# A change to a kernel

A Trainium2 kernel in raw Bass. Each change is traced through the code before it is run; then its result is given, and at the end why.

## The inputs

From the reference program:

~~~python
kernel_name = 'mk_decoder_postln_d1_seqx_r4_37e981'
~~~

The reference program's inputs, by name, type and shape:

~~~text
x: float32 [16, 128, 256]
ctx_512: float32 [16, 128, 128]
itok_BxS2xS_0_7: int32 [16, 128, 128]
L0_attn_W_q: float32 [512, 256]
L0_attn_W_k: float32 [512, 256]
L0_attn_W_v: float32 [256, 256]
L0_attn_W_alpha_w: float32 [512, 256]
L0_attn_W_alpha_b: float32 [512]
L0_attn_W_o: float32 [256, 256]
L0_xattn_proj_in: float32 [8, 512, 256]
L0_xattn_proj_out: float32 [8, 256, 512]
L0_ffn_w1_w: float32 [1024, 256]
L0_ffn_w1_s: float32 [1024]
L0_ffn_w2_w: float32 [1024, 256]
L0_ffn_w2_s: float32 [1024]
L0_ffn_h1_w: float32 [1024, 1024]
L0_ffn_h1_s: float32 [1024]
L0_ffn_h2_w: float32 [1024, 1024]
L0_ffn_h2_s: float32 [1024]
L0_ffn_w3_w: float32 [256, 1024]
L0_ffn_w3_s: float32 [256]
~~~

## The kernel

This version passes the check below. Parts that the changes do not touch are left out, as marked.

~~~python
import math
from contextlib import ExitStack
import numpy as np
import concourse.bass as bass
from concourse import mybir
F32 = mybir.dt.float32
F32R = mybir.dt.float32r
I32 = mybir.dt.int32
ALU = mybir.AluOpType
ACT = mybir.ActivationFunctionType
AX_X = mybir.AxisListType.X
RMAX = bass.bass_isa.ReduceOp.max
P = 128
B, S, D = 16, 128, 256
H, DH = 8, 64
HD = H * DH
E, DX = 8, 512
F = 1024
DC, XC, FC = D // P, DX // P, F // P
J = 4
G = B // J
N = J * S
# ... lines 23 to 30 left out
PIECES = WF // PIECE
assert S == P and B * H == P and WF % PIECE == 0 and PIECES == 2 * (2 * 8 + 6)
def decoder_kernel(nc, x, xT, wproj, wo, alpha_b, ctx, itok, wx, wffn, ffn_s, w3_s, out):
    with ExitStack() as stack:
# ... lines 35 to 45 left out
        def sem(name):
            return stack.enter_context(nc.semaphore(name))
# ... lines 48 to 54 left out
        gates, ident, scales, neq = small("gates", [B, E]), small("ident", [P]), small("scales", [4, FC]), small("neq", [PIECES])
        expert_no = small("expert_no", [E])
        bn, mv, var_eps = small("bn", [J, 6]), small("mv", [J, 2]), small("var_eps", [J])
# ... lines 58 to 84 left out
        bT, aT, mT, decT, betT, eT, rT, BT, AT, B_tok, val = (
# ... lines 86 to 92 left out
        decay = at("decay", o_w + 71680, [J, H * S])
# ... lines 94 to 96 left out
        xn = at("xn", o_w + 24576, [J, D])
# ... lines 98 to 106 left out
        xf_hi, xf_wide = both("xf_hi", o_xh, [DC, N])
        xf_lo = at_r("xf_lo", o_xh + 4096, [DC, N])
# ... lines 109 to 118 left out
        bank = [stack.enter_context(nc.psum_tensor(f"bank{i}", [P, 512], F32)) for i in range(8)]
# ... lines 120 to 142 left out
        s_al_out = sem("al_out")
        s_v_out = sem("v_out")
# ... lines 145 to 157 left out
        s_A_ok = sem("A_ok")
        s_B_T = sem("B_T")
        s_BtokOK = sem("BtokOK")
# ... lines 161 to 164 left out
        s_flag_ok = sem("flag_ok")
        s_attn_ready = sem("attn_ready")
        s_fall_v = sem("fall_v")
        s_fall_vin = sem("fall_vin")
        s_fall_step = sem("fall_step")
        s_fall_chain = sem("fall_chain")
        s_fall_r = sem("fall_r")
        s_fall_rin = sem("fall_rin")
# ... lines 173 to 178 stand in the diff
        s_Mlo_ok = sem("Mlo_ok")
        s_vlo_ok = sem("vlo_ok")
        s_y_mm = sem("y_mm")
        s_yhi_ok = sem("yhi_ok")
        s_ylo_ok = sem("ylo_ok")
        s_o_mm = sem("o_mm")
        s_res_ok = sem("res_ok")
        s_bn_tick = sem("bn_tick")
        s_bn_ok = sem("bn_ok")
        s_mv_ok = sem("mv_ok")
        s_ve_ok = sem("ve_ok")
        s_rstd_ok = sem("rstd_ok")
        s_xn_ok = sem("xn_ok")
# ... lines 192 to 199 left out
        s_gated_ok = sem("gated_ok")
# ... lines 201 to 210 left out
        s_f_ve = sem("f_ve")
        s_f_rstd = sem("f_rstd")
        s_f_xn = sem("f_xn")
        s_f_keep = sem("f_keep")
# ... lines 215 to 220 stand in the diff
        s_f_hf = sem("f_hf")
        s_f_hi = sem("f_hi")
        s_f_lo = sem("f_lo")
        s_e_y = sem("e_y")
        s_e_mul = sem("e_mul")
# ... lines 226 to 232 left out
        abc_in = [sem(f"abc_in{j}") for j in range(J)]
# ... lines 234 to 237 left out
        def groups(eng, body, *more):
            with eng.Fori(0, G - 1) as g:
                body(g, False, *more)
            body(G - 1, True, *more)
        def steps(eng, step, *more):
            step(-1, False, True, True, *more)
            with eng.Fori(0, G - 2) as g:
                step(g, True, True, True, *more)
            step(G - 2, True, True, False, *more)
            step(G - 1, True, False, False, *more)
        def pairs_of_experts(eng, body):
# ... lines 249 to 254 stand in the diff
            sp_.dma_start(v_dram.rearrange("b t d -> t b d"), v_sb[:, :, :]).then_inc(s_fall_v, 16)
            sp_.wait_ge(s_fall_v, 16)
            with sp_.Fori(0, S) as t:
                sp_.wait_ge(s_fall_step, t + 1)
                sp_.dma_start(v_now[:, :], v_dram[:, bass.ds(t, 1), :].rearrange("b o d -> b (o d)").unsqueeze(1).to_broadcast([B, H, D])
# ... lines 260 to 263 left out
            with sp_.Fori(0, B) as b:
                sp_.wait_ge(s_fall_sum, b + 1)
                sp_.dma_start(r_heads[:, :, :], r_dram[bass.ds(b * H, H)].rearrange("h t d -> t h d")).then_inc(s_fall_rin, 16)
            sp_.wait_ge(s_fall_sum, B + 1)
# ... lines 268 to 273 stand in the diff
            dve.memset(r_now[:, :], 0.0)
            with dve.Fori(0, S) as t:
                a_t, b_t = AT[:, bass.ds(t, 1)], BT[:, bass.ds(t, 1)]
                dve.wait_ge(s_fall_vin, t * 16 + 16)
                dve.tensor_scalar(n_now[:, :], v_now[:, :], b_t, None, ALU.mult).then_inc(s_fall_step, 1)
                dve.wait_ge(s_fall_step, t + 2)
                dve.scalar_tensor_tensor(out=raw_now[:, :], in0=r_now[:, :], scalar=a_t, in1=n_now[:, :],
                                         op0=ALU.mult, op1=ALU.add)
                dve.scalar_tensor_tensor(out=mx_now[:, :], in0=r_now[:, :], scalar=a_t, in1=n_now[:, :],
                                         op0=ALU.mult, op1=ALU.max)
                dve.scalar_tensor_tensor(out=sg_now[:, :], in0=r_now[:, :], scalar=a_t, in1=n_now[:, :],
                                         op0=ALU.mult, op1=ALU.min).then_inc(s_fall_chain, 1)
                dve.wait_ge(s_fall_chain, t * 4 + 1)
                dve.scalar_tensor_tensor(out=mx_now[:, :], in0=sg_now[:, :], scalar=-1.0, in1=mx_now[:, :],
                                         op0=ALU.mult, op1=ALU.max).then_inc(s_fall_chain, 1)
                dve.wait_ge(s_fall_chain, t * 4 + 2)
                dve.tensor_scalar(sg_now[:, :], raw_now[:, :], 0.0, 2.0, ALU.is_ge, ALU.mult).then_inc(s_fall_chain, 1)
                dve.wait_ge(s_fall_chain, t * 4 + 3)
                dve.scalar_tensor_tensor(out=sg_now[:, :], in0=sg_now[:, :], scalar=1.0, in1=mx_now[:, :],
                                         op0=ALU.subtract, op1=ALU.mult).then_inc(s_fall_chain, 1)
                dve.wait_ge(s_fall_chain, t * 4 + 4)
                dve.wait_ge(s_fall_rin, t * 16 + 16)
                dve.scalar_tensor_tensor(out=r_now[:, :], in0=sg_now[:, :], scalar=EPS, in1=raw_now[:, :],
                                         op0=ALU.mult, op1=ALU.add).then_inc(s_fall_r, 1)
# ... lines 298 to 307 stand in the diff
                c0, n = COLS[name]
                sp_.dma_start(wp_raw[:, :, c0:c0 + n], wproj[:, :, c0:c0 + n]).then_inc(wp_in[i], 16)
                if i == 0:
                    sp_.dma_start(x0T[:, 0:J], xT[:, 0:J]).then_inc(s_x0T_in, 16)
                if i == 2:
                    sp_.dma_start(bias_b[:, :], alpha_b.partition_broadcast(P)).then_inc(s_bias_in, 16)
            for g in range(G):
                a, b = slice(J * g, J * g + J), slice(J * g + J, J * g + 2 * J)
# ... lines 316 to 319 left out
                if g < G - 1:
# ... lines 321 to 328 left out
            sp_.wait_ge(s_A_ok, 1)
            sp_.dma_start(a_dram, AT[:, :]).then_inc(s_A_out, 16)
            sp_.wait_ge(s_flag_ok, 1)
# ... lines 332 to 336 left out
                sp_.nop()
            def decays(g):
                for j in range(J):
# ... lines 340 to 346 stand in the diff
                sp_.dma_start(wx_raw[:, e, IN], wx[bass.ds(expert, 1), :, IN].rearrange("e p w -> p (e w)")).then_inc(wx_in[e][0], 16)
                sp_.wait_ge(s_down_mm, (units + 2) * J)
                sp_.dma_start(wx_raw[:, e, OUT], wx[bass.ds(expert, 1), :, OUT].rearrange("e p w -> p (e w)")).then_inc(wx_in[e][1], 16)
            load_expert(0, 2, 7)
            sp_.wait_ge(s_M_ok, B + J)
            sp_.dma_start(ctx_sb[:, :, :], ctx).then_inc(s_gate_again, 16)
            sp_.dma_start(itok_sb[:, :, :], itok).then_inc(s_gate_again, 16)
            def pair(p, last):
                for u in range(8):
                    if not last or u < 6:
# ... lines 357 to 365 left out
            sp_.wait_ge(s_up_mm, E * G * XC)
            sp_.dma_start(s3_b[:, :], w3_s.partition_broadcast(P)).then_inc(s_s3_in, 16)
# ... lines 368 to 380 left out
        def _(pool):
# ... lines 382 to 395 left out
            def project(g, last):
                for j in range(J):
# ... lines 398 to 400 left out
                    pool.tensor_tensor(qk[:, j % 2], q_sb[:, j % 2], k_sb[:, j % 2], ALU.mult).then_inc(s_qk_ok, 1)
# ... lines 402 to 405 left out
            def expert_low(e, n):
                for c in range(4):
                    pool.wait_ge(s_wxhi_ok, n * 4 + c + 1)
                    a = slice(c * WX // 4, (c + 1) * WX // 4)
                    pool.tensor_tensor(wx_lo[:, e, a], wx_raw[:, e, a], wx_hi[:, e, a].bitcast(F32), ALU.subtract).then_inc(s_wxlo_ok, 1)
            expert_low(0, 0)
            def start(g, j):
                pool.wait_ge(s_M_ok, g * J + j + 1)
                pool.tensor_tensor(decay[:, j].rearrange("p (h s) -> p h s", h=H), ident[:, :].unsqueeze(1).to_broadcast([P, H, S]),
                                   B_tok[:, bass.ds((g * J + j) * H, H)].unsqueeze(2).to_broadcast([P, H, S]),
                                   ALU.mult).then_inc(s_start_ok, 1)
            def halves_v(g):
                for j in range(J):
                    pool.wait_ge(s_vhi_ok, g * J + j + 1)
                    pool.tensor_tensor(vs_lo[:, j], v_sb[:, bass.ds(g * J + j, 1)].rearrange("p o d -> p (o d)"), vs_hi[:, j].bitcast(F32),
                                       ALU.subtract).then_inc(s_vlo_ok, 1)
            def halves_M(g):
                for j in range(J):
                    pool.wait_ge(s_Mhi_ok, g * J + j + 1)
                    pool.tensor_tensor(M_lo[:, j], M_f[:, j], M_hi[:, j].bitcast(F32), ALU.subtract).then_inc(s_Mlo_ok, 1)
            def root(g):
                pool.wait_ge(s_ve_ok, g + 1)
                pool.tensor_tensor(rstd[:, :], var_eps[:, :], neghalf[:, :], ALU.pow).then_inc(s_rstd_ok, 1)
            def step(g, units, back, front):
# ... lines 430 to 447 stand in the diff
            expert_low(0, 2)
            def pair(p, last):
                expert_low(1, p * 2 + 1)
                if not last:
# ... lines 452 to 458 left out
            pool.partition_all_reduce(wide_all[:, :], wide_col[:, :], P, RMAX).then_inc(s_wide_a, 1)
            pool.wait_ge(s_wide_f, 1)
            wide = pool.value_load(wide_flag[0:1, 0:1], min_val=0, max_val=1)
            def ffn(g, last, exact):
                if exact:
                    for n in range(3 * FC):
                        pool.wait_ge(s_f_hi, g * 3 * FC + n + 1)
                        dst, hi = [(ha_lo, ha_hi), (hb_lo, hb_hi), (ha_lo, ha_hi)][n // FC]
                        pool.tensor_tensor(dst[:, n % FC], hf[:, n % 3], hi[:, n % FC].bitcast(F32), ALU.subtract).then_inc(s_f_lo, 1)
# ... lines 468 to 479 left out
        def _(act):
# ... lines 481 to 494 left out
            def project(g, last):
                for j in range(J):
# ... lines 497 to 499 left out
                    act.activation(q_sb[:, r], bank[r * 3][:, :], ACT.Copy).then_inc(s_q_out, 1)
                    act.wait_ge(s_k_mm, t + 1)
                    act.activation(k_sb[:, r], bank[r * 3 + 1][:, :], ACT.Copy).then_inc(s_k_out, 1)
                    act.wait_ge(s_al_out, t + 3)
# ... lines 504 to 509 left out
                    if not last:
# ... lines 511 to 513 left out
                    act.wait_ge(s_v_out, t + 3)
# ... lines 515 to 518 left out
            def expert_high(e, n):
                for c in range(4):
                    if c % 2 == 0:
                        act.wait_ge(wx_in[e][c // 2], n // 2 * 16 + 16 if isinstance(n, int) else (n - e) * 8 + 16)
# ... lines 523 to 528 stand in the diff
            act.activation(decT[:, :], decT[:, :], ACT.Exp).then_inc(s_tab_exp, 1)
            act.activation(betT[:, :], betT[:, :], ACT.Exp).then_inc(s_tab_exp, 1)
            act.wait_ge(s_attn_ready, 1)
            def halves_v(g):
                for j in range(J):
                    act.wait_ge(s_y_mm, g * J + j + 1)
                    act.activation(vs_hi[:, j], v_sb[:, bass.ds(g * J + j, 1)].rearrange("p o d -> p (o d)"), ACT.Copy).then_inc(s_vhi_ok, 1)
            def half_M(g, j):
                act.wait_ge(s_M_ok, g * J + j + 1 + J)
                act.activation(M_hi[:, j], M_f[:, j], ACT.Copy).then_inc(s_Mhi_ok, 1)
            def halves_y(g):
                for j in range(J):
                    act.wait_ge(s_y_mm, g * J + j + 1 + J)
                    act.wait_ge(s_o_mm, g * J + j + 1)
                    act.activation(yT_hi[:, j], bank[4 + j][:, 0:D].rearrange("p (c s) -> p c s", c=DC), ACT.Copy).then_inc(s_yhi_ok, 1)
            def keep_x(g):
                for j in range(J):
                    act.wait_ge(s_xn_ok, g * J + j + 1)
                    act.activation(x_tok[:, bass.ds(g * J + j, 1)].rearrange("p o d -> p (o d)"), xn[:, j], ACT.Copy).then_inc(s_xkeep_ok, 1)
            def halves_x(g):
                for j in range(J):
                    act.wait_ge(s_xT_mm, g * J + j + 1)
                    act.activation(xT_hi[:, :, bass.ds((g * J + j) * S, S)], bank[4 + j][:, 0:D].rearrange("p (c s) -> p c s", c=DC),
                                   ACT.Copy).then_inc(s_xThi_ok, 1)
            def relu(unit, place, c):
                act.wait_ge(s_up_mm, unit * XC + c + 1)
                act.wait_ge(s_down_mm, (unit + 1) * J)
                act.activation(hx_hi[:, place, c], bank[c % 2][:, :], ACT.Relu).then_inc(s_relu_ok, 1)
            def step(g, units, back, front):
                for c in range(XC):
                    if units:
                        relu(g * 2, 0, c)
                    if c == 1 and back:
# ... lines 562 to 573 stand in the diff
                if back:
                    halves_x(g + 1)
                if front:
                    for j in range(2 if units else 0, J):
                        half_M(g + 2, j)
            halves_v(0)
            for j in range(J):
                half_M(0, j)
            steps(act, step)
            expert_high(0, 2)
            def keep(n0):
# ... lines 585 to 590 stand in the diff
                        relu(p * 8 + u, u % 2, c)
                    if u == 1:
                        expert_high(1, p * 2 + 1)
                    if u == 5 and not last:
# ... lines 595 to 609 stand in the diff
                    act.wait_ge(s_f_mm, (g * 3 * FC + n) + 1)
                    if layer == 0:
                        act.wait_ge(s_f_hf, g * FC + m + 3)
                        act.activation(silu[:, m % 2], bank[2 * (m % 4)][:, :], ACT.Silu, scale=scales[:, 0, m:m + 1]).then_inc(s_f_silu, 1)
                    else:
                        b = bank[m % 4]
                        if exact:
                            act.wait_ge(s_f_lo, g * 3 * FC + n + 1)
                            act.activation(hf[:, n % 3], b[:, :], ACT.Gelu, scale=scales[:, 1 + layer, m:m + 1]).then_inc(s_l_out, 1)
                        else:
                            dst = [hb_wide, ha_wide][layer - 1]
                            act.activation(dst[:, m], b[:, :], ACT.Gelu, scale=scales[:, 1 + layer, m:m + 1]).then_inc(s_l_out, 1)
                    if n == 2 * FC - 1 and not last:
# ... lines 623 to 633 stand in the diff
        def _(pe):
            def product(dst, pairs, inc=None):
                for n, (a, b) in enumerate(pairs):
                    mm = pe.matmul(dst, a, b, start=(n == 0), stop=(n == len(pairs) - 1))
                if inc is not None:
                    mm.then_inc(inc, 1)
                return mm
            def three(a_hi, a_lo, b_hi, b_lo):
                return [(a_hi, b_hi), (a_hi, b_lo), (a_lo, b_hi)]
            def project(g, last):
                for j in range(J):
                    t, r = g * J + j, j % 2
                    pe.wait_ge(s_xs_lo_ok, t + 1)
                    for n, name in enumerate("qkav"):
                        c0, cn = COLS[name]
                        pe.wait_ge(s_wp_lo_ok, n + 1)
                        pe.wait_ge((s_q_out, s_k_out, s_al_out, s_v_out)[n], t + 1)
                        dst = bank[6 + r][:, 0:D] if name == "v" else bank[r * 3 + n][:, :]
                        product(dst, [pair for c in range(DC) for pair in three(
# ... lines 653 to 656 left out
            pe.wait_ge(s_sp_ok, B + 2)
            pe.wait_ge(s_b_red, B + 2)
            pe.wait_ge(s_q_out, B + 2)
            pe.wait_ge(s_k_out, B + 2)
            pe.transpose(bank[0][:, 0:P], b_tok[:, :, :].rearrange("p b h -> p (b h)"), ident[:, :]).then_inc(s_ba_T, 1)
            pe.transpose(bank[1][:, 0:P], a_tok[:, :, :].rearrange("p b h -> p (b h)"), ident[:, :]).then_inc(s_ba_T, 1)
            pe.wait_ge(s_chain, 8)
            pe.transpose(bank[2][:, 0:P], BT[:, :], ident[:, :]).then_inc(s_B_T, 1)
            pe.wait_ge(s_extremes_ok, 1)
# ... lines 666 to 671 stand in the diff
                for j in range(J):
                    t = g * J + j
                    pe.wait_ge(s_Mlo_ok, t + 1)
                    pe.wait_ge(s_vlo_ok, t + 1)
                    pe.wait_ge(s_xTlo_ok, t + 1)
                    for c in range(DC):
                        a = slice(c * P, c * P + P)
                        mm = product(bank[4 + j][:, a], three(vs_hi[:, j, a], vs_lo[:, j, a], M_hi[:, j], M_lo[:, j]))
                    mm.then_inc(s_y_mm, 1)
            def projected(g):
                for j in range(J):
                    t = g * J + j
                    pe.wait_ge(s_ylo_ok, t + 1)
                    pe.wait_ge(s_res_ok, t + 1)
                    product(bank[4 + j][:, D:2 * D], [pair for c in range(DC) for pair in three(
                        yT_hi[:, j, c], yT_lo[:, j, c], wo_hi[:, c], wo_lo[:, c])], s_o_mm)
            def turned(g):
                for j in range(J):
                    pe.wait_ge(s_xn_ok, g * J + j + 1)
                    pe.transpose(bank[4 + j][:, 0:P], xn[:, j, 0:P], ident[:, :])
                    pe.transpose(bank[4 + j][:, P:2 * P], xn[:, j, P:2 * P], ident[:, :]).then_inc(s_xT_mm, 1)
            def up(unit, e, g, c, expert):
# ... lines 694 to 699 left out
                a, cols = slice(c * P, c * P + P), bass.ds(g * N, N)
                product(bank[c % 2][:, :], [pair for i in range(DC) for pair in three(
                    wi_hi[:, i, a], wi_lo[:, i, a], xT_hi[:, i, cols], xT_lo[:, i, cols])], s_up_mm)
            def down(unit, place, e, j, expert):
# ... lines 704 to 709 left out
                for c in range(XC):
                    if j == 0:
                        pe.wait_ge(s_hlo_ok, unit * XC + c + 1 + 2)
                    for i, (x_, w_) in enumerate(three(hx_hi[:, place, c, a], hx_lo[:, place, c, a], wo_h[:, c], wo_l[:, c])):
                        mm = pe.matmul(bank[2 + j % 2][:, 0:D], x_, w_, start=(c == 0 and i == 0), stop=(c == XC - 1 and i == 2))
                mm.then_inc(s_down_mm, 1)
            def step(g, units, back, front):
# ... lines 717 to 727 left out
                if back:
                    turned(g + 1)
                if units:
                    for j in range(J):
                        down(g * 2 + 1, 1, 1, j, 1)
            pe.sem_inc(s_y_mm, J)
            pe.sem_inc(s_o_mm, J)
            pe.sem_inc(s_down_mm, 2 * J)
            steps(pe, step)
            def norm2_T(n0):
                for j in range(J):
                    pe.wait_ge(s_f_xn, n0 + j + 1)
                    pe.transpose(bank[4 + j][:, 0:P], xn2[:, j, 0:P], ident[:, :])
                    pe.transpose(bank[4 + j][:, P:2 * P], xn2[:, j, P:2 * P], ident[:, :]).then_inc(s_f_T, 1)
            def pair(p, last):
# ... lines 743 to 751 stand in the diff
            pairs_of_experts(pe, pair)
            pe.wait_ge(s_wide_f, 1)
            wide = pe.value_load(wide_flag[0:1, 0:1], min_val=0, max_val=1)
            W1, W2, H1, H2, W3 = 0, DC * F, 2 * DC * F, 2 * DC * F + FC * F, 2 * DC * F + 2 * FC * F
            def ffn(g, last, exact):
                wf = wf_hi if exact else wf_raw
                x_parts = [xf_hi, xf_lo] if exact else [xf_wide]
                a_parts = [ha_hi, ha_lo] if exact else [ha_wide]
                b_parts = [hb_hi, hb_lo] if exact else [hb_wide]
                pe.wait_ge(s_f_xlo if exact else s_f_xhi, g * J + J)
                for m in range(FC):
                    r = 2 * (m % 4)
                    if m == 2:
                        pe.wait_ge(s_e_mul, g * J + 1)
                    for o, b in ((W1, r), (W2, r + 1)):
                        pe.wait_ge(s_f_hf, g * FC + m + 1)
                        mm = product(bank[b][:, :], [(wf[:, o + c * F + m * P:o + c * F + m * P + P], part[:, c])
                                                     for c in range(DC) for part in x_parts])
                    mm.then_inc(s_f_mm, 1)
                for layer, (o, parts) in enumerate(((H1, a_parts), (H2, b_parts))):
                    for m in range(FC):
                        n = (layer + 1) * FC + m
                        if m < 4:
                            pe.wait_ge(s_f_hf, g * FC + FC - 2 + 4) if layer == 0 else pe.wait_ge(s_l_out, (g * 2 + layer) * FC - 4 + m + 1)
                        else:
                            pe.wait_ge(s_l_out, (g * 2 + layer) * FC + m - 4 + 1)
                        for k in range(FC):
                            if m == 0:
                                if exact:
                                    pe.wait_ge(s_f_lo, g * 3 * FC + layer * FC + k + 4)
                                elif layer == 0:
                                    pe.wait_ge(s_f_hf, g * FC + k + 1 + 4)
                                else:
                                    pe.wait_ge(s_l_out, g * 2 * FC + k + 1)
                            for i, part in enumerate(parts):
                                mm = pe.matmul(bank[m % 4][:, :], wf[:, o + k * F + m * P:o + k * F + m * P + P], part[:, k],
                                               start=(k == 0 and i == 0), stop=(k == FC - 1 and i == len(parts) - 1))
                        mm.then_inc(s_f_mm, 1)
                    if layer == 0 and not last:
                        norm2_T((g + 1) * J)
                if not last:
                    pe.wait_ge(s_f_xlo if exact else s_f_xhi, (g + 2) * J)
                for pair in ((0, 1), (2, 3)):
                    for k in range(FC):
                        if pair[0] == 0:
                            pe.wait_ge(s_f_lo, g * 3 * FC + 2 * FC + k + 4) if exact else pe.wait_ge(s_l_out, g * 2 * FC + FC + k + 1)
                        for j in pair:
                            a = slice(j * S, j * S + S)
                            for i, part in enumerate(a_parts):
                                mm = pe.matmul(bank[4 + j][:, 0:D], part[:, k, a], wf[:, W3 + k * D:W3 + k * D + D],
                                               start=(k == 0 and i == 0), stop=(k == FC - 1 and i == len(a_parts) - 1))
                            if k == FC - 1:
# ... lines 804 to 809 stand in the diff
                groups(pe, ffn, True)
                pe.nop()
        @block.vector
        def _(dve):
            dve.sem_inc(s_al_out, 2)
            dve.sem_inc(s_v_out, 2)
            dve.sem_inc(s_b_red, 2)
# ... lines 817 to 822 stand in the diff
                dve.tensor_tensor(wp_lo[:, :, c0:c0 + cn], wp_raw[:, :, c0:c0 + cn], wp_hi[:, :, c0:c0 + cn].bitcast(F32),
                                  ALU.subtract).then_inc(s_wp_lo_ok, 1)
            dve.wait_ge(s_bias_in, 16)
            dve.wait_ge(s_const_ok, 2)
            def gate(b, e, scratch):
                dve.scalar_tensor_tensor(
                    out=scratch, in0=itok_sb[:, bass.ds(b, 1)].rearrange("p b k -> p (b k)"), scalar=expert_no[:, bass.ds(e, 1)],
                    in1=ctx_sb[:, bass.ds(b, 1)].rearrange("p b k -> p (b k)"), op0=ALU.is_equal, op1=ALU.mult,
                    accum_out=gates[:, bass.ds(b, 1), bass.ds(e, 1)].rearrange("p b e -> p (b e)"))
            def project(g, last):
                for j in range(J):
# ... lines 834 to 836 left out
                    dve.tensor_tensor(al[:, r], bank[r * 3 + 2][:, :], bias_b[:, :], ALU.add).then_inc(s_al_out, 1)
                    dve.wait_ge(s_v_mm, t + 1)
                    dve.tensor_scalar(sgn[:, :], bank[6 + r][:, 0:D], 0.0, 2 * EPS, ALU.is_ge, ALU.mult).then_inc(s_sgn_ok, 1)
                    dve.wait_ge(s_sgn_ok, t + 1)
                    dve.scalar_tensor_tensor(out=v_sb[:, bass.ds(t, 1)].rearrange("p o d -> p (o d)"), in0=sgn[:, :], scalar=EPS,
                                             in1=bank[6 + r][:, 0:D], op0=ALU.subtract, op1=ALU.add).then_inc(s_v_out, 1)
                    dve.wait_ge(s_qk_ok, t + 3)
                    dve.tensor_reduce(b_tok[:, bass.ds(t, 1)].rearrange("p o h -> p (o h)"), qk[:, r].rearrange("p (h d) -> p h d", h=H),
                                      AX_X, ALU.add).then_inc(s_b_red, 1)
# ... lines 846 to 848 left out
                    dve.scalar_tensor_tensor(out=sp[:, r], in0=al[:, r], scalar=0.0, in1=sp[:, r], op0=ALU.max,
                                             op1=ALU.add).then_inc(s_sp_sum, 1)
                    dve.wait_ge(s_sp_sum, t + 1)
                    dve.tensor_reduce(a_tok[:, bass.ds(t, 1)].rearrange("p o h -> p (o h)"), sp[:, r].rearrange("p (h d) -> p h d", h=H),
                                      AX_X, ALU.add).then_inc(s_sp_ok, 1)
# ... lines 854 to 872 left out
            dve.tensor_tensor(wo_lo[:, :, :], wo_raw[:, :, :], wo_hi[:, :, :].bitcast(F32), ALU.subtract).then_inc(s_wo_lo_ok, 1)
# ... lines 874 to 880 left out
            dve.tensor_tensor(AT[:, :], AT[:, :], rT[:, :], ALU.mult).then_inc(s_A_ok, 1)
            dve.tensor_reduce(extremes[:, 2:3], BT[:, :], AX_X, ALU.min)
            dve.wait_ge(s_A_ok, 1)
            dve.tensor_reduce(extremes[:, 0:1], AT[:, :], AX_X, ALU.max).then_inc(s_extremes_ok, 1)
            dve.wait_ge(s_B_T, 1)
            dve.tensor_copy(B_tok[:, :], bank[2][:, 0:S]).then_inc(s_BtokOK, 1)
            dve.wait_ge(s_extremes_T, 1)
            rows = bank[3][0:1, 0:3 * P].rearrange("o (i n) -> o i n", i=3)
            dve.tensor_reduce(extreme[0:1, 0:2], rows[:, 0:2], AX_X, ALU.max)
            link(dve.tensor_reduce(extreme[0:1, 2:3], rows[:, 2], AX_X, ALU.min))
            dve.tensor_scalar(products[0:1, 0:1], extreme[0:1, 0:1], extreme[0:1, 1:2], None, ALU.mult)
            link(dve.tensor_scalar(products[0:1, 1:2], extreme[0:1, 2:3], EPS / 2.02, None, ALU.mult))
            dve.tensor_tensor(flag[0:1, :], products[0:1, 0:1], products[0:1, 1:2], ALU.is_gt).then_inc(s_flag_ok, 1)
            dve.wait_ge(s_flag_ok, 1)
            dve.wait_ge(s_BtokOK, 1)
            stepwise = dve.value_load(flag[0:1, 0:1], min_val=0, max_val=1)
            with dve.If(stepwise > 0):
                step_path(dve)
                dve.nop()
            with dve.Else():
# ... lines 901 to 910 stand in the diff
                for j in range(J):
                    if have is not None:
# ... lines 913 to 918 stand in the diff
                    dve.bn_aggr(mv[:, j], bn[:, j]).then_inc(means, 1)
                dve.wait_ge(means, n0 + J)
                dve.tensor_scalar(var_eps[:, :], mv[:, :, 1], LN_EPS, None, ALU.add).then_inc(var, 1)
            def norm_apply(row, dst, g, root, normed):
                dve.wait_ge(root, g + 1)
# ... lines 924 to 930 stand in the diff
                dve.wait_ge(s_scan_ok, g * J + j + 1 + J)
                dve.tensor_reduce(M_f[:, j], decay[:, j].rearrange("p (h s) -> p s h", h=H), AX_X, ALU.add).then_inc(s_M_ok, 1)
            def halves_y(g):
                for j in range(J):
                    dve.wait_ge(s_yhi_ok, g * J + j + 1)
                    dve.tensor_tensor(yT_lo[:, j], bank[4 + j][:, 0:D].rearrange("p (c s) -> p c s", c=DC), yT_hi[:, j].bitcast(F32),
                                      ALU.subtract).then_inc(s_ylo_ok, 1)
            def group_row(g, j):
                return x_tok[:, bass.ds(g * J + j, 1)].rearrange("p o d -> p (o d)")
            def residual(g):
# ... lines 941 to 947 stand in the diff
                    cols = bass.ds((g * J + j) * S, S)
                    dve.tensor_tensor(xT_lo[:, :, cols], bank[4 + j][:, 0:D].rearrange("p (c s) -> p c s", c=DC),
                                      xT_hi[:, :, cols].bitcast(F32), ALU.subtract).then_inc(s_xTlo_ok, 1)
            def low(unit, place, c):
                dve.wait_ge(s_relu_ok, unit * XC + c + 1)
                dve.scalar_tensor_tensor(out=hx_lo[:, place, c], in0=bank[c % 2][:, :], scalar=0.0, in1=hx_hi[:, place, c].bitcast(F32),
                                         op0=ALU.max, op1=ALU.subtract).then_inc(s_hlo_ok, 1)
            def gated(unit, g, j, expert):
                dve.wait_ge(s_down_mm, unit * J + j + 1 + 2 * J)
                dve.wait_ge(s_gated_ok, unit * J + j + 1)
                gate = gates[:, bass.ds(g * J + j, 1), bass.ds(expert, 1)].rearrange("p b e -> p (b e)")
                dve.scalar_tensor_tensor(out=group_row(g, j), in0=bank[2 + j % 2][:, 0:D], scalar=gate, in1=group_row(g, j),
                                         op0=ALU.mult, op1=ALU.add).then_inc(s_gated_ok, 1)
            def step(g, units, back, front):
                for c in range(XC):
                    if units:
                        low(g * 2, 0, c)
                    if c == 1 and back:
                        halves_y(g + 1)
                    if c in (0, 2) and front:
                        scan(g + 2, c // 2)
                if back:
                    residual(g + 1)
                if front:
# ... lines 972 to 998 stand in the diff
            steps(dve, step)
            def take_piece(p, u, i):
                n = ((p - 1) * 8 + u) * 2 + i
# ... lines 1002 to 1004 left out
                dve.scalar_tensor_tensor(out=stage[:, i], in0=stage[:, i], scalar=1.0, in1=wf_hi[:, bass.ds(n * PIECE, PIECE)].bitcast(F32),
                                         op0=ALU.mult, op1=ALU.not_equal, accum_out=neq[:, bass.ds(n, 1)]).then_inc(s_stage_used, 1)
            def norm2_stats(n0):
# ... lines 1008 to 1013 stand in the diff
                for u in range(8):
# ... lines 1015 to 1020 stand in the diff
                        if not last:
                            gate(u * 2 + c // 2, p * 2 + 2 + c % 2, masked_late[:, c])
                    if u == 5 and last:
                        dve.wait_ge(s_stage_used, PIECES + 2)
                        dve.tensor_reduce(wide_col[:, :], neq[:, :], AX_X, ALU.max).then_inc(s_wide_c, 1)
                        norm2_stats(0)
                    if u == 6 and last:
                        norm2_apply(0, 0)
                        dve.wait_ge(s_wide_a, 1)
# ... lines 1030 to 1045 stand in the diff
            dve.wait_ge(s_small_in, 16)
            def ffn(g, last, exact):
                for n in range(3 * FC):
                    layer, m = divmod(n, FC)
                    dst = [ha_hi, hb_hi, ha_hi][layer]
                    if layer == 0:
                        dve.wait_ge(s_f_silu, g * FC + m + 1)
                        if exact:
                            dve.wait_ge(s_f_lo, g * 3 * FC + n + 1)
# ... lines 1055 to 1057 left out
                        dve.scalar_tensor_tensor(out=o, in0=bank[2 * (m % 4) + 1][:, :], scalar=scales[:, 1, m:m + 1], in1=silu[:, m % 2],
                                                 op0=ALU.mult, op1=ALU.mult).then_inc(s_f_hf, 1)
                        if exact:
                            dve.wait_ge(s_f_hf, g * FC + m + 1 + 4)
                    elif exact:
                        dve.wait_ge(s_l_out, g * 2 * FC + (layer - 1) * FC + m + 1)
                    if exact:
                        dve.tensor_copy(dst[:, m], hf[:, n % 3]).then_inc(s_f_hi, 1)
# ... lines 1066 to 1068 left out
                    if n == 2 * FC + 1 and not last and exact:
                        norm2_low((g + 1) * J)
                for j in range(J):
                    t = g * J + j
                    dve.wait_ge(s_e_y, t + 1)
                    dve.tensor_tensor(y_s[:, j % 2], bank[4 + j][:, 0:D], s3_b[:, :], ALU.mult).then_inc(s_e_mul, 1)
                    dve.wait_ge(s_e_mul, t + 2)
                    row = x_tok[:, bass.ds(t, 1)].rearrange("p o d -> p (o d)")
                    dve.tensor_tensor(row, y_s[:, j % 2], row, ALU.add).then_inc(s_e_add, 1)
                for j in range(J):
                    dve.wait_ge(out_done[j], 16 * g + 16)
                norm_stats(g * J, lambda j: group_row(g, j), s_e_add, 0, s_e_bn, s_e_mv, s_e_ve)
                norm_apply(lambda j: group_row(g, j), xo, g, s_e_rstd, s_e_xo)
            for j in range(J):
                dve.sem_inc(out_done[j], 16)
            with dve.If(wide > 0):
# ... lines 1085 to 1091 stand in the diff
    return np.ascontiguousarray(np.asarray(w).T.reshape(chunks, P, -1).transpose(1, 0, 2))
def laid_out(i):
    a = {k: np.asarray(v) for k, v in i.items()}
    words = lambda *ws: np.ascontiguousarray(np.concatenate([w.reshape(P, -1) for w in ws], axis=1))
    return {
        "x": np.ascontiguousarray(a["x"]),
        "xT": np.ascontiguousarray(a["x"].reshape(B, S, DC, P).transpose(3, 0, 2, 1)),
        "wproj": np.concatenate([tiled(a["L0_attn_" + n], DC) for n in ("W_q", "W_k", "W_alpha_w", "W_v")], axis=2),
        "wo": tiled(a["L0_attn_W_o"], DC),
# ... lines 1101 to 1103 left out
        "wx": np.stack([words(tiled(a["L0_xattn_proj_in"][e], DC), tiled(a["L0_xattn_proj_out"][e], XC)) for e in range(E)]),
        "wffn": words(tiled(a["L0_ffn_w1_w"], DC), tiled(a["L0_ffn_w2_w"], DC), tiled(a["L0_ffn_h1_w"], FC),
# ... lines 1106 to 1120 left out
~~~

## The check

Each version is built for the chip and then run in the instruction-level simulator with its race detector on. The run must end, and the outputs must be finite and agree with the reference within bounds. A version can fail by a data race, a semaphore race, a deadlock, NaN or inf, wrong values, a read of memory that it has not written, or a refusal by the build. The simulator fills memory that was never written with NaN and refuses most reads of bytes that still belong to an earlier tile.

## Change 1, to the kernel above

~~~diff
--- before.py
+++ after.py
@@ -173,6 +173,7 @@
         s_fall_sum = sem("fall_sum")
         s_scan_ok = sem("scan_ok")
         s_start_ok = sem("start_ok")
+        s_spread = sem("spread")
         s_M_ok = sem("M_ok")
         s_Mhi_ok = sem("Mhi_ok")
         s_vhi_ok = sem("vhi_ok")
@@ -215,6 +216,7 @@
         s_f_T = sem("f_T")
         s_f_xhi = sem("f_xhi")
         s_f_xlo = sem("f_xlo")
+        s_f_first = sem("f_first")
         s_f_mm = sem("f_mm")
         s_l_out = sem("l_out")
         s_f_silu = sem("f_silu")
@@ -249,6 +251,7 @@
             with eng.Fori(1, E // 2 - 1) as p:
                 body(p, False)
             body(E // 2 - 1, True)
+        SPREAD = [bank[4:6], bank[6:8], bank[0:2], bank[2:4]]
         IN, OUT = slice(0, DC * DX), slice(DC * DX, WX)
         COLS = {"q": (0, HD), "k": (HD, HD), "a": (2 * HD, HD), "v": (3 * HD, D)}
         def step_path_dma(sp_):
@@ -268,6 +271,8 @@
             sp_.dma_start(a_dram, AT[:, :]).then_inc(s_A_out, 16)
             sp_.wait_ge(s_A_out, 32)
         def step_path(dve):
+            dve.wait_ge(s_start_ok, J)
+            dve.wait_ge(s_spread, J)
             dve.sem_inc(s_fall_step, 1)
             dve.sem_inc(s_fall_rin, 16)
             dve.sem_inc(s_fall_sum, 1)
@@ -298,10 +303,15 @@
                 dve.wait_ge(s_fall_r, t + 1)
             dve.memset(AT[:, :], 0.0)
             dve.memset(B_tok[:, :], 1.0 / H)
+            for j in range(J):
+                for i in range(2):
+                    dve.memset(SPREAD[j][i][:, :], 0.0)
             with dve.Fori(0, B) as b:
                 dve.wait_ge(s_fall_rin, 16 * S + 16 + 16 + b * 16)
                 dve.tensor_reduce(v_sb[:, bass.ds(b, 1)].rearrange("p o d -> p (o d)"), r_heads[:, :, :].rearrange("p h d -> p d h"),
                                   AX_X, ALU.add).then_inc(s_fall_sum, 1)
+            for n in range(J * H):
+                dve.tensor_scalar(decay[:, n // H, n % H * S:n % H * S + S], ident[:, :], 1.0 / H, None, ALU.mult)
         @block.sync
         def _(sp_):
             for i, name in enumerate("qkav"):
@@ -340,7 +350,7 @@
                     sp_.wait_ge(s_scan_ok, g * J + j + 1)
                     sp_.dma_start(a_bc[:, j], a_dram[bass.ds((g * J + j) * H, H), :].rearrange("h s -> (h s)").partition_broadcast(P)
                                   ).then_inc(abc_in[j], 16)
-            with sp_.Fori(0, G) as g:
+            with sp_.Fori(1, G) as g:
                 decays(g)
             def load_expert(e, expert, units):
                 sp_.wait_ge(s_up_mm, units * XC)
@@ -430,18 +440,18 @@
                 if front:
                     for j in range(J):
                         start(g + 2, j)
-                        if j == 1 and not units:
-                            root(g + 1)
-                if back and (units or not front):
+                if back:
                     root(g + 1)
+                if front:
+                    halves_v(g + 2)
                 if not units:
                     expert_low(1, 1)
                 if front:
-                    halves_v(g + 2)
                     halves_M(g + 2)
-            pool.wait_ge(s_attn_ready, 1)
+            pool.wait_ge(s_BtokOK, 1)
             for j in range(J):
                 start(0, j)
+            pool.wait_ge(s_attn_ready, 1)
             halves_v(0)
             halves_M(0)
             steps(pool, step)
@@ -523,6 +533,7 @@
                     a = slice(c * WX // 4, (c + 1) * WX // 4)
                     act.activation(wx_hi[:, e, a], wx_raw[:, e, a], ACT.Copy).then_inc(s_wxhi_ok, 1)
             expert_high(0, 0)
+            expert_high(1, 1)
             act.wait_ge(s_wo_in, 16)
             act.activation(wo_hi[:, :, :], wo_raw[:, :, :], ACT.Copy).then_inc(s_wo_hi_ok, 1)
             act.wait_ge(s_tab_d, 2)
@@ -562,12 +573,10 @@
                         halves_y(g + 1)
                 if front:
                     halves_v(g + 2)
-                if not units:
-                    expert_high(1, 1)
                 for c in range(XC):
                     if units:
                         relu(g * 2 + 1, 1, c)
-                    if c == 0 and back:
+                    if c == 2 and back:
                         keep_x(g + 1)
                     if c > 1 and front and units:
                         half_M(g + 2, c - 2)
@@ -585,6 +594,12 @@
                 for j in range(J):
                     act.wait_ge(s_f_xn, n0 + j + 1)
                     act.activation(x_tok[:, bass.ds(n0 + j, 1)].rearrange("p o d -> p (o d)"), xn2[:, j], ACT.Copy).then_inc(s_f_keep, 1)
+            def norm2_T(n0, exact, done=s_f_xhi):
+                for j in range(J):
+                    act.wait_ge(s_f_T, n0 + j + 1)
+                    src = bank[4 + j][:, 0:D].rearrange("p (c s) -> p c s", c=DC)
+                    dst = (xf_hi if exact else xf_wide)[:, :, j * S:j * S + S]
+                    act.activation(dst, src, ACT.Copy).then_inc(done, 1)
             def pair(p, last):
                 for u in range(8):
                     for c in range(XC):
@@ -595,15 +610,10 @@
                         expert_high(0, p * 2 + 2)
                     if u == 7 and last:
                         keep(0)
+                        norm2_T(0, True)
             pairs_of_experts(act, pair)
             act.wait_ge(s_wide_f, 1)
             wide = act.value_load(wide_flag[0:1, 0:1], min_val=0, max_val=1)
-            def norm2_T(n0, exact):
-                for j in range(J):
-                    act.wait_ge(s_f_T, n0 + j + 1)
-                    src = bank[4 + j][:, 0:D].rearrange("p (c s) -> p c s", c=DC)
-                    dst = (xf_hi if exact else xf_wide)[:, :, j * S:j * S + S]
-                    act.activation(dst, src, ACT.Copy).then_inc(s_f_xhi, 1)
             def ffn(g, last, exact):
                 for n in range(3 * FC):
                     layer, m = divmod(n, FC)
@@ -623,11 +633,11 @@
                         keep((g + 1) * J)
                         norm2_T((g + 1) * J, exact)
             with act.If(wide > 0):
-                norm2_T(0, False)
+                act.wait_ge(s_f_xlo, J)
+                norm2_T(0, False, s_f_first)
                 groups(act, ffn, False)
                 act.nop()
             with act.Else():
-                norm2_T(0, True)
                 groups(act, ffn, True)
                 act.nop()
         @block.tensor
@@ -666,6 +676,17 @@
             for i in range(3):
                 mm = pe.transpose(bank[3][0:1, i * P:i * P + P], extremes[:, i:i + 1], ident[:, :])
             mm.then_inc(s_extremes_T, 1)
+            pe.wait_ge(s_A_ok, 1)
+            pe.wait_ge(s_v_out, B + 2)
+            pe.wait_ge(s_al_out, B + 2)
+            for j in range(J):
+                if j == J - 1:
+                    pe.wait_ge(s_flag_ok, 1)
+                for h in range(H):
+                    n = j * H + h
+                    mm = pe.matmul(SPREAD[j][h // 4][:, h % 4 * S:h % 4 * S + S], ident[:, n:n + 1].to_broadcast([P, P]), AT[:, :],
+                                   start=True, stop=True)
+                mm.then_inc(s_spread, 1)
             pe.wait_ge(s_attn_ready, 1)
             pe.wait_ge(s_wo_lo_ok, 1)
             def mixed(g):
@@ -743,9 +764,9 @@
                 for c in range(XC):
                     up(p * 8, 0, 0, c, p * 2)
                 for u in range(8):
-                    if u == 7 and last:
-                        norm2_T(0)
                     for c in range(XC):
+                        if u == 7 and last and c == 2:
+                            norm2_T(0)
                         if u < 7:
                             up(p * 8 + u + 1, (u + 1) // G, (u + 1) % G, c, p * 2 + (u + 1) // G)
                         down(p * 8 + u, u % 2, u // G, c, p * 2 + u // G)
@@ -804,6 +825,7 @@
                                 mm.then_inc(s_e_y, 1)
             with pe.If(wide > 0):
                 pe.wait_ge(s_raw_in, 16)
+                pe.wait_ge(s_f_first, J)
                 groups(pe, ffn, False)
                 pe.nop()
             with pe.Else():
@@ -817,6 +839,7 @@
             dve.sem_inc(s_qk_ok, 2)
             dve.sem_inc(s_sp_ok, 2)
             dve.sem_inc(s_scan_ok, J)
+            dve.sem_inc(s_M_ok, J)
             for n, name in enumerate("qkav"):
                 c0, cn = COLS[name]
                 dve.wait_ge(s_wp_hi_ok, n + 1)
@@ -901,10 +924,12 @@
                 dve.nop()
             dve.sem_inc(s_res_ok, J)
             dve.sem_inc(s_xTlo_ok, J)
-            dve.sem_inc(s_M_ok, J)
             dve.sem_inc(s_hlo_ok, 2)
             dve.sem_inc(s_gated_ok, 2)
             dve.sem_inc(s_stage_used, 2)
+            dve.sem_inc(s_f_hf, 4)
+            dve.sem_inc(s_f_lo, 3)
+            dve.sem_inc(s_e_mul, 1)
             dve.wait_ge(s_xtok_in, 16)
             dve.memset(products[:, :], 0.0).then_inc(s_attn_ready, 1)
             def norm_stats(n0, row, have, extra, stats, means, var):
@@ -913,6 +938,8 @@
                         dve.wait_ge(have, n0 + j + 1 + extra)
                         dve.sem_inc(s_bn_tick, 1)
                     dve.bn_stats(bn[:, j], row(j)).then_inc(stats, 1)
+                norm_means(n0, stats, means, var)
+            def norm_means(n0, stats, means, var):
                 for j in range(J):
                     dve.wait_ge(stats, n0 + j + 1)
                     dve.sem_inc(s_bn_tick, 1)
@@ -924,7 +951,7 @@
                 for j in range(J):
                     dve.tensor_scalar(dst[:, j], row(j), mv[:, j, 0:1], rstd[:, j:j + 1], ALU.subtract, ALU.mult).then_inc(normed, 1)
             def scan(g, j):
-                dve.wait_ge(abc_in[j], 16 * g + 16)
+                dve.wait_ge(abc_in[j], 16 * g)
                 dve.wait_ge(s_start_ok, g * J + j + 1)
                 dve.tensor_tensor_scan(decay[:, j], a_bc[:, j], decay[:, j], 0.0, ALU.mult, ALU.add).then_inc(s_scan_ok, 1)
             def sum_heads(g, j):
@@ -941,7 +968,10 @@
                 for j in range(J):
                     dve.wait_ge(s_o_mm, g * J + j + 1 + J)
                     dve.tensor_tensor(group_row(g, j), bank[4 + j][:, D:2 * D], group_row(g, j), ALU.add).then_inc(s_res_ok, 1)
-                norm_stats(g * J, lambda j: group_row(g, j), s_res_ok, J, s_bn_ok, s_mv_ok, s_ve_ok)
+                    dve.wait_ge(s_res_ok, g * J + j + 1 + J)
+                    dve.sem_inc(s_bn_tick, 1)
+                    dve.bn_stats(bn[:, j], group_row(g, j)).then_inc(s_bn_ok, 1)
+                norm_means(g * J, s_bn_ok, s_mv_ok, s_ve_ok)
             def halves_x(g):
                 for j in range(J):
                     dve.wait_ge(s_xThi_ok, g * J + j + 1)
@@ -972,27 +1002,32 @@
                     scan(g + 2, 2)
                 if units:
                     low(g * 2 + 1, 1, 0)
-                if back:
-                    norm_apply(lambda j: group_row(g + 1, j), xn, g + 1, s_rstd_ok, s_xn_ok)
                 for c in range(XC):
                     if units:
                         if c < XC - 1:
                             low(g * 2 + 1, 1, c + 1)
                         gated(g * 2, g, c, 0)
+                    if c == 0 and back:
+                        norm_apply(lambda j: group_row(g + 1, j), xn, g + 1, s_rstd_ok, s_xn_ok)
                     if front:
                         if c == 0:
                             scan(g + 2, 3)
                         elif c < 3 and units:
                             sum_heads(g + 2, c - 1)
-                if back:
-                    halves_x(g + 1)
                 for j in range(J):
                     if units:
                         gated(g * 2 + 1, g, j, 1)
+                    if j == 0 and back:
+                        halves_x(g + 1)
                     if front and (j < 2 or not units):
                         sum_heads(g + 2, j + (2 if units else 0))
             for j in range(J):
-                scan(0, j)
+                dve.wait_ge(s_spread, j + 1)
+                dve.wait_ge(s_start_ok, j + 1)
+                for i in range(2):
+                    half = slice(i * H // 2 * S, (i + 1) * H // 2 * S)
+                    scanned = dve.tensor_tensor_scan(decay[:, j, half], SPREAD[j][i][:, :], decay[:, j, half], 0.0, ALU.mult, ALU.add)
+                scanned.then_inc(s_scan_ok, 1)
                 if j > 0:
                     sum_heads(0, j - 1)
             sum_heads(0, J - 1)
@@ -1008,6 +1043,12 @@
                 norm_stats(n0, lambda j: x_tok[:, bass.ds(n0 + j, 1)].rearrange("p o d -> p (o d)"), None, 0, s_f_bn, s_f_mv, s_f_ve)
             def norm2_apply(n0, g):
                 norm_apply(lambda j: x_tok[:, bass.ds(n0 + j, 1)].rearrange("p o d -> p (o d)"), xn2, g, s_f_rstd, s_f_xn)
+            def norm2_low(n0):
+                for j in range(J):
+                    dve.wait_ge(s_f_xhi, n0 + j + 1)
+                    src = bank[4 + j][:, 0:D].rearrange("p (c s) -> p c s", c=DC)
+                    cols = slice(j * S, j * S + S)
+                    dve.tensor_tensor(xf_lo[:, :, cols], src, xf_hi[:, :, cols].bitcast(F32), ALU.subtract).then_inc(s_f_xlo, 1)
             def pair(p, last):
                 for c in range(XC):
                     low(p * 8, 0, c)
@@ -1015,6 +1056,8 @@
                     for c in range(XC):
                         if u < 7:
                             low(p * 8 + u + 1, (u + 1) % 2, c)
+                        if u == 7 and c == 3 and last:
+                            norm2_low(0)
                         gated(p * 8 + u, u % G, c, p * 2 + u // G)
                         if c < 2 and (not last or u < 6):
                             take_piece(p, u, c)
@@ -1030,16 +1073,7 @@
                         dve.tensor_scalar(wide_flag[:, :], wide_all[:, :], 0.0, None, ALU.is_gt).then_inc(s_wide_f, 1)
             dve.wait_ge(s_gate_again, 32)
             pairs_of_experts(dve, pair)
-            def norm2_low(n0):
-                for j in range(J):
-                    dve.wait_ge(s_f_xhi, n0 + j + 1)
-                    src = bank[4 + j][:, 0:D].rearrange("p (c s) -> p c s", c=DC)
-                    cols = slice(j * S, j * S + S)
-                    dve.tensor_tensor(xf_lo[:, :, cols], src, xf_hi[:, :, cols].bitcast(F32), ALU.subtract).then_inc(s_f_xlo, 1)
             dve.wait_ge(s_gated_ok, B * E + 2)
-            dve.sem_inc(s_f_hf, 4)
-            dve.sem_inc(s_f_lo, 3)
-            dve.sem_inc(s_e_mul, 1)
             dve.wait_ge(s_wide_f, 1)
             wide = dve.value_load(wide_flag[0:1, 0:1], min_val=0, max_val=1)
             dve.wait_ge(s_s3_in, 16)
@@ -1085,7 +1119,6 @@
                 groups(dve, ffn, False)
                 dve.nop()
             with dve.Else():
-                norm2_low(0)
                 groups(dve, ffn, True)
                 dve.nop()
 def tiled(w, chunks):
~~~

### Trace

1. Hunks in order.
 - New semaphores `s_spread`, `s_f_first`; new list `SPREAD` of bank pairs (4,5), (6,7), (0,1), (2,3).
 - `step_path`: two entry waits, memsets of the SPREAD banks, `decay` set to ident/H.
 - SP: `decays` runs from g=1.
 - Pool: `root`, `halves_v` and `expert_low` reordered; `start(0, j)` moves ahead of `s_attn_ready`, behind `s_BtokOK`.
 - Act: `expert_high(1, 1)` earlier; `keep_x` at c==2; `norm2_T(0, True)` moves into the last pair; the wide branch uses `s_f_first`.
 - PE: 32 spreading matmuls; `norm2_T(0)` at u==7, c==2; wait on `s_f_first`.
 - DVE: `s_M_ok` preset earlier; presets of `s_f_hf`, `s_f_lo`, `s_e_mul` move from after the expert pairs to before attention; bn_stats interleaved; `scan` waits 16*g; `norm_apply` and `halves_x` moved; group 0 scans from PSUM; `norm2_low(0)` runs inside the last pair, before `gated` at c=3.

2. Spreading matmul. The stationary operand is column n of `ident` repeated, so out[m, s] = AT[n, s]. For j=0, n is 0..7 and heads 0..3 fill bank 4 (4*128 = 512 fp32, one bank), heads 4..7 bank 5. Each has start=True over its own columns. The Trainium skill's PSUM page says that clears bits, not data, so the earlier heads' values survive.

3. Are those banks free? Projection for r=1 used banks 3, 4 and 5, and v used 6 and 7; PE waits q_out, k_out, v_out and al_out at B+2 = 18, which is 16 trips plus the preset 2. Banks 0 and 1 held the transposes that feed AT and BT; `s_A_ok` follows their use. Banks 2 and 3 are written only after `s_flag_ok`, which DVE increments after copying bank 2 and reducing the rows of bank 3.

4. Are they reused before the scans end? `mixed(0)` at j=0 writes bank 4 after `s_Mlo_ok` 1, which follows M_ok and so the scan of banks 4 and 5. At j=2 it writes bank 6, and Mlo 3 follows the scan of banks 6 and 7. Expert products on banks 0..3 need the normalised x of group 0, hence all of `mixed(0)`. The scan has one PSUM input, which is legal on the Vector engine.

5. Group 0 start: `start(0, j)` waits `s_M_ok` j+1, and the preset J now stands at the head of DVE's stream, so no cycle forms with `step_path`'s wait on `s_start_ok` J. Whether `decay` aliases a buffer live at that time depends on left-out address lines.

6. SP: for g=1 `decays` waits `s_scan_ok` 4+j+1, that is scan(0, j); `scan(1, j)` waits abc_in[j] at 16, its first load. For g=3 it waits 48, the third load. Counts agree.

7. `expert_high(1, 1)` waits wx_in[1] at 16. The printed SP lines after `s_A_ok` hold no first load of expert 1, so it lies in left-out lines before; nothing printed makes it wait for Act's later work.

8. The step order at g=-1: Pool starts group 1 (M_ok 5..8 met by sum_heads(0, ·)), then root(0) waits `s_ve_ok` 1 from DVE's residual(0). DVE needs only start(1,0) and start(1,1) before that. `halves_v(1)` on Pool waits Act's copies, which wait y_mm from `mixed(0)`. No circle.

9. Middle step g=0: DVE runs low(1,1,0), low(1,1,1), gated, then norm_apply(1). Act's relu for c=0..2 precedes keep_x(1), which needs xn_ok from norm_apply; low(1,1,1) needs only relu c=1. PE's turned(1) follows, then the downs of unit 1. DVE's `halves_x` after the first gated waits Act's halves_x, which waits turned. Closed. xn of group 1 is overwritten only after DVE passed halves_x(0), and Act does keep_x(0) before halves_x(0).

10. `residual` waits `s_res_ok` g*J+j+1+J right after its own increment, then bn_stats; `norm_means` counts bn_ok as before.

11. Early `norm2_T(0)`: xf_hi and xf_lo start at o_xh. The xT operands are last read by the ups for u=7, issued during u=6, before PE's transposes at u=7, c=2. `norm2_low(0)` sits after gated c=2 and before gated c=3; PE's transposes need only `s_f_xn`, given at u==6. No deadlock.

12. Moved presets: what did their old place order? Formerly `dve.wait_ge(s_gated_ok, B * E + 2)` came first, then `dve.sem_inc(s_f_hf, 4)`. PE's ffn waits `s_f_hf` at g*FC+m+1, and it writes banks r = 2*(m%4) and r+1: m=0 banks 0,1; m=1 banks 2,3; m=2 banks 4,5. So that preset told PE that every expert result in banks 2 and 3 had been read. Now it is given before attention.

13. Which wait replaces it? PE after the pairs: `s_wide_f` 1 (given at u==6), value_load, Else, `groups(pe, ffn, True)`. In ffn(0): `s_f_xlo` at 0*4+4 = 4; m=0 waits f_hf 1, preset 4; m=1 waits f_hf 2, still the preset; then matmuls into bank 2 and bank 3. The e_mul wait is only at m==2 and is preset too. The ffn body is printed whole and has no `s_gated_ok` wait.

14. DVE at u=7, last: c=2 gated reads bank 2; c=3 runs `norm2_low(0)`, whose fourth `then_inc(s_f_xlo, 1)` satisfies PE; only then `gated(p*8+7, 3, 3, ...)` reads `bank[2 + j % 2]` with j=3, bank 3. It waits down_mm, already raised by PE's last down. Nothing PE waits on follows that read: bank 2's reader is covered by the xlo increment, bank 3's is not. The write of bank 3 for m=1 and the read of bank 3 by the last gated are thus unordered. The DVE-side wait on `s_gated_ok` B*E+2 still exists, but it no longer gates PE.

15. The wide branch: PE waits `s_f_first` J, from Act, which waits `s_f_xlo` J, again before gated c=3; the same gap. Both branches carry it.

16. Remaining: in `step_path`, `decay` writes by DVE are read by DVE's scan without an own-completion wait; this matters only if the flag is set.

17. Weighing: groups, scans and step order hold up in the printed lines. The last gated read of bank 3 against PE's ffn write at m=1 has no ordering left, on whichever branch runs. Values may well come out right in simulated time, since m=0 takes PE a while, but the race detector should report the unordered pair on bank 3. Forecast: a data race.

Verdict before the run: it fails with a data race (chance of passing: 10 in 100).

### Result

The version failed with a data race.

~~~text
PsumBankConflict: PSUM bank conflict (core 0): PE WRITE(bank3) and the earlier DVE READ(bank3) both use PSUM bank 3, partitions 0-31, and nothing orders them: the earlier instruction is DVE instruction #753 and engine PE is only synchronized with DVE instructions through #752.
Prior Instruction I-9449 : DVE TensorScalarPtr wait:S[gated_ok]>=128 out=[dt.float32@x_tok_49_set+3840:[[4096, 128], [1, 256]]] in=[dt.float32@bank3_set:[[512, 128], [1, 256]], dt.float32@gates_52_set+127:[[128, 128], [1, 1]], dt.float32@x_tok_49_set+3840:[[4096, 128], [1, 256]]] op0=AluOpType.mult reverse0=False op1=AluOpType.add reverse1=False apply_transpose=False is_tensor_scalar_addr=False is_scalar_tensor_tensor=True is_tensor_tensor_scan=False negate_second_output=False  update:S[gated_ok]++1
Current Instruction I-6034 :  PE Matmult wait:S[f_hf]>=R[PE_tmp_6026] out=[dt.float32@bank3_set:[[512, 128], [1, 512]]] in=[dt.float32r@xf_hi_r_130_set:[[1024, 128], [1, 512]], dt.float32r@wf_hi_r_128_set+2176:[[22528, 128], [1, 128]]] start_tensor_calc=True stop_tensor_calc=False tile_size=(128, 128) tile_position=(0, 0) 
~~~

## Trying a fix

Steps 12 to 15 found it: DVE #753 is the last `gated`, with `wait:S[gated_ok]>=128`, and PE knows DVE only through #752, the fourth `s_f_xlo`. The moved `s_f_hf` preset must be replaced by a wait that counts that read; placed before `pe.If`, it covers both branches.

~~~diff
--- before.py
+++ after.py
@@ -772,4 +772,5 @@
                         down(p * 8 + u, u % 2, u // G, c, p * 2 + u // G)
             pairs_of_experts(pe, pair)
+            pe.wait_ge(s_gated_ok, B * E + 2)
             pe.wait_ge(s_wide_f, 1)
             wide = pe.value_load(wide_flag[0:1, 0:1], min_val=0, max_val=1)
~~~

The preset 2 and 128 gated increments reach 130 only when the last read of bank 3 has completed, so either `ffn` writes after it. DVE already waits for that count, and all the downs precede the PE wait, so no circle forms. Act's first `Silu` again follows the last `gated` through `s_f_mm`. The remaining risk is an alias in left-out address lines, or a second race on the moved `norm2_low` that this one hid. Chance of passing: 85 in 100.

The patched version passed the check.

The pass confirms that the ordering gap was the fault and that the new wait makes no circle; the patched version was not run on a chip, and no moved hunk is proven alone. The patch cures both branches by placement, but orders more than needed: `ffn` m=0 writes only banks 0 and 1, and its overlap with the last `gated` is given up. Moving `norm2_low(0)` behind that `gated` would be another way by the printed waits, but it was not run.

## Why change 1 failed

The rule is that a TensorE write and a VectorE read of one bank and quadrant need an order between them. The Trainium skill's PSUM page says that at once they raise an error and the read mostly returns wrong data. Before the change `dve.wait_ge(s_gated_ok, B * E + 2)` stood ahead of `dve.sem_inc(s_f_hf, 4)`, which protected the read. Whether the two overlap on a chip is not run.

The trace in hindsight. The forecast of a data race was right, and steps 12 to 14 decided it.

Step 9 has a slip: "xn of group 1 is overwritten"; it is group 0's `xn` that group 1's `norm_apply` overwrites. Step 11 has another: "xf_hi and xf_lo start at o_xh"; `xf_lo` is placed at `o_xh + 4096`, and the lines that would show the xT operands at those addresses are left out.

Step 15's gap in the wide branch follows from the printed waits; no run shows that branch on its own. Step 16's doubt about `decay` is untouched by the repair, so the patched version still has those lines, and its pass does not show that the flagged path is safe. Step 5 left the aliasing of `decay` to unseen lines, step 7 leaned on them for expert 1's first load, and step 17's timing remark was a guess.

To carry over. When a semaphore preset is moved ahead of a wait that stood before it, list every consumer that used the preset as proof of that wait, and check that its accesses are still ordered, directly or through other waits, after the accesses that the wait covered and that they conflict with. Here the conflict was over a PSUM bank.
